# A change to a kernel

A Trainium2 kernel in raw Bass. Each change is traced through the code before it is run; then its result is given, and at the end why.

## The inputs

From the reference program:

~~~python
kernel_name = 'mk_adaln_d4_jaxref_r8_7a2975'
~~~

The reference program's inputs, by name, type and shape:

~~~text
L0_attn_x: float32 [8, 256, 128]
L0_attn_W_qkv: float32 [128, 384]
L0_attn_b_qkv: float32 [384]
L0_attn_W_out: float32 [128, 128]
L0_attn_b_out: float32 [128]
L0_ffn_norm1_w: float32 [128]
L0_ffn_norm2_w: float32 [128]
L0_ffn_Wq: float32 [128, 128]
L0_ffn_Wdkv: float32 [64, 128]
L0_ffn_Wuk: float32 [128, 64]
L0_ffn_Wuv: float32 [128, 64]
L0_ffn_Wo: float32 [128, 128]
L0_ffn_ln_g: float32 [64]
L0_ffn_ln_b: float32 [64]
L0_ffn_gate_w: float32 [4, 128]
L0_ffn_gate_b: float32 [4]
L0_ffn_W1: float32 [4, 512, 128]
L0_ffn_b1: float32 [4, 512]
L0_ffn_W2: float32 [4, 128, 512]
L0_ffn_b2: float32 [4, 128]
L0_c: float32 [8, 128]
L0_wmod: float32 [128, 768]
L1_attn_Wq: float32 [128, 128]
L1_attn_bq: float32 [128]
L1_attn_Wk: float32 [128, 128]
L1_attn_bk: float32 [128]
L1_attn_Wv: float32 [128, 128]
L1_attn_bv: float32 [128]
L1_attn_Wo: float32 [128, 128]
L1_attn_bo: float32 [128]
L1_attn_entropy_ema: float32 [16]
L1_attn_entropy_threshold: float32 [16]
L1_ffn_router_w: float32 [32, 128]
L1_ffn_router_bias: float32 [32]
L1_ffn_gate_w: float32 [32, 128, 128]
L1_ffn_up_w: float32 [32, 128, 128]
L1_ffn_down_w: float32 [32, 128, 128]
L1_ffn_sgate_w: float32 [512, 128]
L1_ffn_sup_w: float32 [512, 128]
L1_ffn_sdown_w: float32 [128, 512]
L1_c: float32 [8, 128]
L1_wmod: float32 [128, 768]
L2_attn_wq: float32 [128, 128]
L2_attn_bq: float32 [128]
L2_attn_wk: float32 [128, 128]
L2_attn_bk: float32 [128]
L2_attn_wv: float32 [128, 128]
L2_attn_bv: float32 [128]
L2_attn_wo: float32 [128, 128]
L2_attn_bo: float32 [128]
L2_ffn_proj: float32 [128, 16]
L2_ffn_C1: float32 [16, 64]
L2_ffn_Win1: float32 [129, 64]
L2_ffn_Wout1: float32 [512, 64]
L2_ffn_C2: float32 [16, 64]
L2_ffn_Win2: float32 [513, 64]
L2_ffn_Wout2: float32 [128, 64]
L2_c: float32 [8, 128]
L2_wmod: float32 [128, 768]
L3_attn_ln_gamma: float32 [128]
L3_attn_ln_beta: float32 [128]
L3_attn_w_qkv: float32 [128, 3072]
L3_attn_w_out: float32 [1024, 128]
L3_ffn_gate_w: float32 [1, 128, 8]
L3_ffn_experts: float32 [8, 128, 128]
L3_c: float32 [8, 128]
L3_wmod: float32 [128, 768]
~~~

## The kernel

This version passes the check below. Parts that the changes do not touch are left out, as marked.

~~~python
import numpy as np
from contextlib import ExitStack
import concourse.bass as bass
from concourse import mybir
F32 = mybir.dt.float32
BF16 = mybir.dt.bfloat16
I32 = mybir.dt.int32
ALU = mybir.AluOpType
ACT = mybir.ActivationFunctionType
AX = mybir.AxisListType
P = 128
B, S, D = 8, 256, 128
T = S // P
H = 16
HD = D // H
HPG = 2
NG = H // HPG
PARTS = 3
SLOTS = [(0, 0), (1, 0), (2, 0), (0, 1), (1, 1), (0, 2)]
ALI_ROWS = 2 * PARTS
HALF = NG // 2
EXPANDS = HPG * len(SLOTS)
# ... lines 23 to 31 left out
LN_EPS, RMS_EPS = 1e-5, 1e-6
# ... lines 33 to 46 left out
PHASES = ["l0_attn", "l0_ffn", "l1_attn", "l1_ffn", "l2_attn", "l2_ffn", "l3_attn", "l3_ffn", "l3_out"]
WEIGHED = PHASES[:-1]
# ... lines 49 to 54 left out
COLUMNS = {
# ... lines 56 to 70 left out
    at, out = 0, {}
# ... lines 72 to 76 left out
    def __init__(self, sem, per, passes=PASSES, before=0):
        self.sem, self.per = sem, per
        self.base = {}
        total = before
        for ph in PHASES:
# ... lines 82 to 85 left out
DVE_STEPS = {"l0_ffn": 25, "l1_attn": 181, "l1_ffn": 4, "l2_ffn": 3, "l3_attn": 7, "l3_out": 36}
FRONT_STEPS = {"l0_ffn": 41, "l1_attn": 20, "l3_attn": 64}
# ... lines 88 to 93 stand in the diff
GROUP = H // 2
PV_COLS = GROUP * (HD + 1)
UNITS = [("wide", 0, 0), ("wide", 0, 4), ("half", 0, 0), ("wide", 1, 8), ("wide", 1, 12), ("half", 1, 8)]
NU = len(UNITS)
class Tally:
    def __init__(self, sem, per):
        self.sem, self.per = sem, per
    def __call__(self, m, n):
        return m * self.per + n
def adaln_program(nc, x_in, c_in, const_in, ali_in, weights_in, out):
    ctx = ExitStack()
    with ctx:
# ... lines 106 to 118 left out
        def C(name, rows=P):
            at, n = consts_at[name]
            return const[0:rows, at:at + n]
        places = {ph: offsets(COLUMNS[ph]) for ph in WEIGHED}
        region = [sb(f"weights{i}", [P, max(places[ph][1] for ph in WEIGHED[i::2])]) for i in range(2)]
        def W(ph, name, rows=P):
# ... lines 125 to 129 left out
        identb = sb("identb", [P, P], BF16)
        future = sb("future", [P, P], BF16)
        future_t = sb("future_t", [P, P], BF16)
        minus_half = sb("minus_half", [P, B * T])
        xb = sb("xb", [P, T, D])
# ... lines 135 to 142 left out
        stats = sb("stats", [P, T, 6])
        moments = sb("moments", [P, T, 2])
        square = sb("square", [P, T])
        var = sb("var", [P, T])
        rstd = sb("rstd", [P, T])
# ... lines 148 to 160 left out
        V = sb("V", [P, T, H * HD3])
# ... lines 162 to 168 left out
        small = [sb(f"small{i}", [P, T * E1]) for i in range(10)]
# ... lines 170 to 174 left out
        part, span = (small[4][:, i * ROWS1:(i + 1) * ROWS1] for i in range(2))
# ... lines 176 to 184 left out
        def halves(buffer):
            axes = " ".join("abc"[:len(buffer.shape) - 1])
            return buffer.rearrange(f"p {axes} -> p ({axes})").bitcast(BF16).rearrange("p (j k) -> p j k", k=S)
# ... lines 188 to 199 left out
        parts = sb("parts", [P, 2 * PARTS, S], BF16)
        def pair(rows, of_query, of_key):
            first, last = PARTS - 1 - of_query, PARTS + of_key
            return parts[rows, first:last + 1:last - first, :]
# ... lines 204 to 208 left out
        def rows(first, n):
# ... lines 210 to 230 left out
        ps = ctx.enter_context(nc.psum_tensor("bank", [P, 8, 512], F32))
        pb = [ps[:, i, :] for i in range(8)]
        stacks = [stack] + [halves(big[:, 8 * i:8 * i + 8, :]).rearrange("p (g side) n -> p g side n", side=2) for i in range(2)]
        staging = rows(16, 16)
# ... lines 235 to 245 left out
        ones_f, ones_h = probs[0:PARTS * GROUP, 2, 0:S], probs[0:PARTS * GROUP, 2, 0:P].bitcast(BF16)
        nmax_t = nmax[:].rearrange("p h t -> p (h t)").rearrange("p (t h) -> p t h", t=T)
# ... lines 248 to 253 stand in the diff
        every = dict.fromkeys(PHASES, 1)
        attn = ("l0_ffn", "l1_attn", "l3_attn")
# ... lines 256 to 264 left out
        loaded = [once(f"weights_loaded_{ph}") for ph in WEIGHED]
        pass_done = signal("pass_done", **every)
        wide = ("l1_ffn", "l2_ffn", "l3_ffn")
# ... lines 268 to 288 left out
        ali_loaded, stacks_clear = once("ali_loaded"), once("stacks_clear")
# ... lines 290 to 298 left out
        norm_var, norm_rstd, normed_ready, norm_turned, norm_feat = (
            tally(n, 1) for n in ("norm_var", "norm_rstd", "normed_ready", "norm_turned", "norm_feat"))
        qk_psum, qk_taken, value_psum, value_taken, parts_split = (
            tally(n, 1) for n in ("qk_psum", "qk_taken", "value_psum", "value_taken", "parts_split"))
        stack_in = [tally(f"stack_in{u}", 16 * EXPANDS) for u in range(2)]
        score_psum, score_max, turned_psum, turned_exp, weighed_psum = (
            tally(n, NU) for n in ("score_psum", "score_max", "turned_psum", "turned_exp", "weighed_psum"))
        nmax_split, nmax_psum, nmax_taken, weighed_taken = (
# ... lines 307 to 354 left out
            return row.unsqueeze(1).to_broadcast([P, T, row.shape[1]])
        def score_banks(ph):
# ... lines 357 to 368 stand in the diff
            return slice(64 * (h % 2), 64 * (h % 2) + 64), h // 2
        def risen(e):
# ... lines 371 to 377 left out
        mix = rows(17, 1).rearrange("p (j e) -> p j e", e=E2)
        RANK_BANKS = (0, 1, 6, 7)
        def turned_input(ph):
            return front_n[:] if ph in ("l0_ffn", "l3_attn") else xb[:]
# ... lines 382 to 387 stand in the diff
            stage = staging.rearrange("p (g side n) -> p g side n", side=2, n=S)
            for i in range(HPG):
                at = 64 * i + STACK_ROWS
# ... lines 391 to 399 stand in the diff
                    if not first:
                        sp.wait_ge(scores_psum.sem, scores_psum(ph, b, (u - 1) * H // 2))
                    for i in range(HPG):
                        for slot, of in enumerate(SLOTS):
                            to = slice(64 * i + HD * slot, 64 * i + HD * slot + HD)
                            at = slice((2 * i + u) * HD * HALF, (2 * i + u + 1) * HD * HALF)
                            sp.dma_start(stack[to, u * HALF:(u + 1) * HALF], pair(at, *of)).then_inc(stacked[u].sem, 16)
            def expand_piped(ph):
                if ph == "l2_attn":
                    sp.wait_ge(stacks_clear, 9)
                    for st in stacks:
                        for i in range(HPG):
                            sp.dma_start(st[64 * i + MAX_ROW:64 * i + FULL_ROWS, :, 1, :], ones_h).then_inc(ali_loaded, 16)
                    sp.wait_ge(ali_loaded, 16 * HPG * (2 + STACKS))
                else:
                    sp.wait_ge(stacks_clear, 4)
# ... lines 416 to 430 stand in the diff
                    sp.wait_ge(pass_done.sem, pass_done(ph, 0, 1))
                    load(i + 1)
                if ph in PIPED:
                    expand_piped(ph)
                if ph in narrow_phases:
                    expand(ph, 0, ph == "l0_ffn")
                    with sp.Fori(0, B - 1) as b:
                        expand(ph, b + 1)
            sp.wait_ge(pass_done.sem, sum(PASSES.values()) + 1)
            sp.dma_start(out.rearrange("b (t p) d -> p (b t) d", p=P), x[:]).then_inc(stored, 16)
            sp.wait_ge(stored, 16)
        @block.gpsimd
        def _(pool):
            nc.gpsimd.memset(identb[:], 0.0).then_inc(masks_ready, 1)
            nc.gpsimd.memset(future[:], 0.0).then_inc(masks_ready, 1)
            nc.gpsimd.memset(future_t[:], 0.0).then_inc(masks_ready, 1)
# ... lines 447 to 454 left out
            def prepare(ph, b):
                for n in range(n_front_norm[ph]):
                    pool.wait_ge(front_var.sem, front_var(ph, b, n + 1))
                    nc.gpsimd.tensor_tensor(rstd[:], var[:], minus_half[:, 0:T], ALU.pow).then_inc(front_rstd.sem, 1)
            def finish(ph, b):
                pool.wait_ge(var_ready.sem, var_ready(ph, b, 1))
                nc.gpsimd.tensor_tensor(main_rstd[:], main_var[:], minus_half[:, 0:T], ALU.pow).then_inc(rstd_ready.sem, 1)
            linked = [0]
            def link(ins):
                linked[0] += 1
                ins.then_inc(link_pool, 1)
# ... lines 466 to 474 stand in the diff
                if m % B:
                    pool.wait_ge(nmax_psum.sem, nmax_psum(m - 1, u + 1))
                of = nmax_t[:, :, GROUP * u:GROUP * (u + 1)].rearrange("p t (a i) -> p t i a", i=HPG)
                to = nmax_parts[u].rearrange("p (t i r a) -> p t i r a", t=T, i=HPG, r=PARTS)
                link(nc.gpsimd.tensor_copy(to[:, :, :, 0, :], of))
                link(nc.gpsimd.tensor_tensor(nmax_rest, of, to[:, :, :, 0, :], ALU.subtract))
                link(nc.gpsimd.tensor_copy(to[:, :, :, 1, :], nmax_rest))
                link(nc.gpsimd.tensor_tensor(nmax_rest, nmax_rest, to[:, :, :, 1, :], ALU.subtract))
# ... lines 483 to 493 stand in the diff
                link(nc.gpsimd.tensor_tensor(qk_rest, qk_rest, part(1), ALU.subtract))
                nc.gpsimd.tensor_copy(part(2), qk_rest).then_inc(parts_split.sem, 1)
# ... lines 496 to 507 stand in the diff
                        for u in range(2):
# ... lines 509 to 525 stand in the diff
                    continue
                if ph in FRONT_STEPS:
# ... lines 528 to 537 left out
                for n in range(n_wide_norm[ph]):
                    pool.wait_ge(wide_var_ready.sem, wide_var_ready(ph, 0, n + 1))
                    nc.gpsimd.tensor_tensor(wide_rstd, wide_var, minus_half[:], ALU.pow).then_inc(wide_rstd_ready.sem, 1)
# ... lines 541 to 545 left out
        def _(pe):
            mm = nc.tensor.matmul
            def wide_front(ph, logits):
                pe.wait_ge(pass_done.sem, pass_done(ph, 0, 1))
# ... lines 550 to 590 left out
            def scores(ph, b, h, blocks):
                rows, g = rows_of(h)
                n_banks = len(score_banks(ph))
                bank = pb[score_banks(ph)[h % n_banks]]
# ... lines 595 to 685 left out
            def mod_piped(ph):
                pe.wait_ge(pass_done.sem, pass_done(ph, 0, 1))
# ... lines 688 to 692 left out
                pe.wait_ge(silu_spread, PIPED[ph] // B + 1)
                for b in range(B):
                    last = mm(scored[:, b * D:(b + 1) * D], silu_n[:, b, :], W(ph, "wmod")[:, 2 * D:3 * D], start=True, stop=True)
                last.then_inc(mod_psum, 1)
            def scores_piped(m, k):
                kind, u, h0 = UNITS[k]
                if k == 0:
# ... lines 700 to 711 stand in the diff
                kind, u, h0 = UNITS[k]
                if k % 3 == 0:
                    pe.wait_ge(nmax_in[u].sem, nmax_in[u](m + 1, 0))
                if m + k:
# ... lines 716 to 724 stand in the diff
                kind, u, h0 = UNITS[k]
                pe.wait_ge(turned_exp.sem, turned_exp(m, k + 1))
                if k == 0:
                    pe.wait_ge(value_taken.sem, value_taken(m, 1))
                if k % 3 == 0 and m % B:
                    pe.wait_ge(weighed_taken.sem, weighed_taken(m - 1, u + 1))
                n = S if kind == "wide" else P
                t = 0 if kind == "wide" else 1
                probs_k = turned_probs[(m * NU + k) % TURNS]
                for j in range(1024 // n):
                    h, c = h0 + j, column(j, n)
                    last = mm(pb[4 + u][0:PV_COLS, S - n:S], v_padded[m % 2][t][:, h * PV_COLS:(h + 1) * PV_COLS],
                              probs_k[:, c:c + n], start=k % 3 == 0 and j == 0, stop=k % 3 == 2 and j == GROUP - 1)
                last.then_inc(weighed_psum.sem, 1)
# ... lines 739 to 752 stand in the diff
                pe.wait_ge(mod_taken, 2 * (m // B) + 1)
                if m % B:
                    pe.wait_ge(qk_taken.sem, qk_taken(m - 1, 1))
                if m % B >= 3:
                    pe.wait_ge(value_taken.sem, value_taken(m - 3, 1))
                for t in range(T):
                    last = nc.tensor.transpose(pb[6][:, t * P:(t + 1) * P], xb[:, t, :], C("ident"))
                last.then_inc(norm_turned.sem, 1)
            def project_qk(ph, m):
                pe.wait_ge(norm_feat.sem, norm_feat(m, 1))
# ... lines 763 to 777 stand in the diff
                        at = (2 * t + u) * PV_COLS
                        last = nc.tensor.transpose(pb[7][:, at:at + PV_COLS], o_rows[u][:, t * P:(t + 1) * P], C("ident", PV_COLS)[:, 0:PV_COLS])
                last.then_inc(back_psum.sem, 1)
            def turn_tokens(m):
                pe.wait_ge(o_ready_n.sem, o_ready_n(m, 1))
                for t in range(T):
                    last = nc.tensor.transpose(pb[7][:, t * P:(t + 1) * P], o_tokens[:, t * D:(t + 1) * D], C("ident"))
                last.then_inc(o_psum_n.sem, 1)
            def project_out(ph, m):
                pe.wait_ge(o_feat_n.sem, o_feat_n(m, 1))
                for t in range(T):
# ... lines 789 to 822 stand in the diff
                mm(pb[0][:, S:2 * S], W(ph, "wqr"), next_feat[:], start=True, stop=True).then_inc(proj_psum.sem, 1)
# ... lines 824 to 1100 left out
        def _(dve):
# ... lines 1102 to 1222 left out
            def row_max(ph, b, h, blocks):
                dve.wait_ge(scores_psum.sem, scores_psum(ph, b, h + 1))
                bank = pb[score_banks(ph)[h % len(score_banks(ph))]]
# ... lines 1226 to 1279 left out
            def split_step(ph, b, n):
# ... lines 1281 to 1284 left out
                part = pair(slice(0, P), n // 2, n // 2)
# ... lines 1286 to 1290 left out
                else:
                    V_.tensor_copy(part, left).then_inc(parts_ready.sem, 1)
# ... lines 1293 to 1301 left out
            def intake_values(ph, b):
                dve.wait_ge(proj_psum.sem, proj_psum(ph, b, 2))
                V_.tensor_tensor(V[:, :, 0:D], tiles(pb[5][:, S:S + T * D]), both(W(ph, "bv")), ALU.add).then_inc(qkv_ready.sem, 1)
            def intake_values_and_ones(ph, b):
                dve.wait_ge(proj_psum.sem, proj_psum(ph, b, 2))
                v1 = V[:, :, 0:H * (HD + 1)].rearrange("p t (h d) -> p t h d", h=H)
                for t in range(T):
                    last = V_.tensor_tensor(v1[:, t, :, 0:HD], pb[5][:, S + t * D:S + (t + 1) * D].rearrange("p (h d) -> p h d", h=H),
# ... lines 1310 to 1312 left out
            def link(ins):
                linked[0] += 1
                ins.then_inc(link_dve, 1)
# ... lines 1316 to 1339 stand in the diff
                of = PIPED[ph] // B
                V_.tensor_copy(silu_n, silu_c[:, layer * B:(layer + 1) * B].unsqueeze(2).to_broadcast([P, B, P])).then_inc(silu_spread, 1)
                dve.wait_ge(mod_psum, 2 * of + 1)
                link(V_.tensor_copy(shift_n, pb[6][:, 0:B]))
                V_.tensor_scalar(scale_n, pb[6][:, B:2 * B], 1.0, None, ALU.add).then_inc(mod_taken, 1)
            def gates_piped(ph):
                dve.wait_ge(mod_psum, 2 * (PIPED[ph] // B) + 2)
                link(V_.tensor_scalar(mag_n, scored, -1.0, 0.25, ALU.mult, ALU.max))
                link(V_.tensor_scalar(two_n, scored, 0.0, 2.0, ALU.is_ge, ALU.mult))
                linkup()
                link(V_.tensor_tensor(mag_n, scored, mag_n, ALU.max))
                linkup()
                V_.scalar_tensor_tensor(gates_n, two_n, 1.0, mag_n, ALU.subtract, ALU.mult).then_inc(mod_taken, 1)
                dve.wait_ge(mod_taken, 2 * (PIPED[ph] // B) + 2)
            def max_piped(m, k):
                kind, u, h0 = UNITS[k]
# ... lines 1356 to 1359 left out
                to = nmax_t[:, t, h0:h0 + 1024 // n].rearrange("p (a i) -> p i a", i=HPG)
                V_.tensor_reduce(to, scored.rearrange("p (i a n) -> p i a n", i=HPG, n=n), AX.X, ALU.max, negate=True).then_inc(score_max.sem, 1)
            def intake_piped(ph, m):
                dve.wait_ge(qk_psum.sem, qk_psum(m, 1))
                if m % B:
                    dve.wait_ge(parts_split.sem, parts_split(m - 1, 1))
                V_.tensor_scalar(qk_compact[:, 0, :], pb[6][:, 0:S], W(ph, "bq"), HD ** -0.5, ALU.add, ALU.mult)
                V_.tensor_scalar(qk_compact[:, 1, :], pb[6][:, S:2 * S], W(ph, "bk"), None, ALU.add).then_inc(qk_taken.sem, 1)
            def values_piped(ph, m):
# ... lines 1369 to 1373 left out
                wide = GROUP * (PV_COLS + HD + 1)
# ... lines 1375 to 1380 left out
                last.then_inc(value_taken.sem, 1)
            def tokens_piped(m):
# ... lines 1383 to 1386 left out
                V_.tensor_tensor(o_tokens.rearrange("p (x d) -> p x d", d=HD), back[:, :, 0:HD],
                                 rinv_n.unsqueeze(2).to_broadcast([P, T * H, HD]), ALU.mult).then_inc(o_ready_n.sem, 1)
            def result_piped(ph, m):
# ... lines 1390 to 1393 left out
                link(V_.tensor_tensor(sum_b[:], sum_b[:], both(gates_n[:, b * D:(b + 1) * D]), ALU.mult))
                linkup()
                row = x[:, b * T:(b + 1) * T, :]
                V_.tensor_tensor(row, row, sum_b[:], ALU.add).then_inc(pass_done.sem, 1)
            def piped(ph):
                if ph == "l2_attn":
                    dve.wait_ge(pass_done.sem, pass_done(ph, 0, 1))
# ... lines 1401 to 1426 stand in the diff
                front_settle(ph, b)
            def rope(dst, bank, cos, sin, ph, b):
                rope_parts(bank, cos, sin, ph, b)
                return V_.tensor_tensor(dst, rope_c[:], rope_s[:], ALU.add)
            def l0_square(ph, b):
                front_settle(ph, b)
                for t in range(T):
                    front_step_of(V_.bn_stats(stats[:, t, :], xb[:, t, :]))
# ... lines 1435 to 1442 left out
                V_.tensor_scalar(var[:], square[:], RMS_EPS, None, ALU.add).then_inc(front_var.sem, 1)
# ... lines 1444 to 1454 left out
            def l0_latent_stats(ph, b):
# ... lines 1456 to 1462 left out
                V_.tensor_scalar(var[:], moments[:, :, 1], LN_EPS, None, ALU.add).then_inc(front_var.sem, 1)
# ... lines 1464 to 1489 left out
            def l0_ffn(b, following, ph="l0_ffn"):
# ... lines 1491 to 1525 left out
                step(V_.tensor_tensor(order, order, both(C("first")), ALU.mult))
# ... lines 1527 to 1531 left out
                for e in range(E0):
                    dve.wait_ge(expert_psum.sem, expert_psum(ph, b, e + 1))
                    settle(ph, b)
                    for t in range(T):
                        ins = V_.scalar_tensor_tensor(sum_b[:, t, :], pb[6 + e % 2][:, t * D:(t + 1) * D], pick[:, t, e:e + 1],
# ... lines 1537 to 2016 left out
            def l3_route():
# ... lines 2018 to 2024 left out
                rows = routes[:].rearrange("p t b e -> p (t b) e")
# ... lines 2026 to 2072 left out
            def l3_out(p, following, ph="l3_out"):
                count[0] = 0
                dve.wait_ge(pass_done.sem, pass_done(ph, p, 1))
# ... lines 2076 to 2079 left out
                for r in range(2):
                    dve.wait_ge(expert_psum.sem, expert_psum(ph, p, r + 1))
                    for e in range(E3):
                        for t in range(T):
                            o = pb[4 * r + 2 * t + e // 4][:, e % 4 * D:(e % 4 + 1) * D]
                            w, to = chosen[:, t, r, e:e + 1], pair_sum[:, r * T + t, :]
# ... lines 2086 to 2098 left out
            V_.memset(minus_half[:], -0.5).then_inc(fixed_ready, 1)
            dve.wait_ge(fixed_ready, 3)
# ... lines 2101 to 2108 stand in the diff
            V_.memset(gap[:], 0.0).then_inc(pass_done.sem, 1)
            dve.wait_ge(loaded[0], 16)
            piped("l0_attn")
            dve.wait_ge(loaded[1], 16)
            dve.wait_ge(pass_done.sem, pass_done("l0_ffn", 0, 1))
            V_.memset(stack, 0.0).then_inc(stacks_clear, 1)
            dve.wait_ge(stacks_clear, 5)
# ... lines 2116 to 2119 left out
            dve.wait_ge(loaded[2], 16)
# ... lines 2121 to 2125 left out
            dve.wait_ge(loaded[3], 16)
# ... lines 2127 to 2130 left out
            dve.wait_ge(loaded[4], 16)
            piped("l2_attn")
            dve.wait_ge(loaded[5], 16)
# ... lines 2134 to 2137 left out
            dve.wait_ge(loaded[6], 16)
# ... lines 2139 to 2142 left out
            dve.wait_ge(loaded[7], 16)
# ... lines 2144 to 2150 left out
        def _(act):
# ... lines 2152 to 2160 left out
            def take_front(ph, b, n=1, width=P):
                act.wait_ge(front_turned.sem, front_turned(ph, b, n))
                nc.scalar.activation(next_feat[0:width, :], pb[5][0:width, 0:T * P], ACT.Copy).then_inc(front_feat.sem, 1)
            def take_out(ph, b, n=1):
                act.wait_ge(turned.sem, turned(ph, b, n))
                nc.scalar.activation(feat[:], pb[1][:, 0:T * P], ACT.Copy).then_inc(feat_ready.sem, 1)
            def exp(ph, b, h, blocks, first=False):
# ... lines 2168 to 2172 left out
                bank = pb[score_banks(ph)[h % len(score_banks(ph))]]
# ... lines 2174 to 2184 left out
            def exp_piped(m, k):
# ... lines 2186 to 2191 left out
                nc.scalar.activation(turned_probs[n % TURNS], turned_scores, ACT.Exp).then_inc(turned_exp.sem, 1)
            def place_max(m, u):
# ... lines 2194 to 2200 stand in the diff
                    act.dma_start(stacks[m % STACKS][64 * i + MAX_ROW:64 * i + FULL_ROWS, u * HALF:(u + 1) * HALF, 0, :], of).then_inc(nmax_in[u].sem, 16)
            def take_weighed(m, u):
# ... lines 2203 to 2205 left out
                nc.scalar.activation(o_rows[u], pb[4 + u][0:PV_COLS, 0:S], ACT.Copy).then_inc(weighed_taken.sem, 1)
            def take_normed(m):
                act.wait_ge(norm_turned.sem, norm_turned(m, 1))
                if m % B >= FEATS:
                    act.wait_ge(value_psum.sem, value_psum(m - FEATS, 1))
                b = m % B
                nc.scalar.activation(feat_ring[:, m % FEATS, :], pb[6][:, 0:S], ACT.Identity,
                                     bias=shift_n[:, b:b + 1], scale=scale_n[:, b:b + 1]).then_inc(norm_feat.sem, 1)
            def take_tokens(m):
                act.wait_ge(o_psum_n.sem, o_psum_n(m, 1))
                if m % B:
# ... lines 2217 to 2240 stand in the diff
                take_front(ph, b, 2, 64)
            def l0_ffn(b, following, ph="l0_ffn"):
# ... lines 2243 to 2255 left out
            def l1_exps(ph, b, h):
                act.wait_ge(max_ready.sem, max_ready(ph, b, h + 1))
                bank = pb[score_banks(ph)[h % len(score_banks(ph))]]
# ... lines 2259 to 2349 left out
def shape_constants():
    out = {"ident": np.eye(P)}
    row = np.arange(P)
    out["first"] = np.tile(np.arange(E0, 0, -1.0), (P, 1))
# ... lines 2354 to 2358 left out
def alibi_rows():
    slope = (2.0 ** (-8.0 / H * (np.arange(H) + 1))).astype(np.float32)
    part = []
# ... lines 2362 to 2389 left out
def column(v):
    return by_dimension(v[None, :]).T
# ... lines 2392 to 2437 left out
    for i, ph in enumerate(WEIGHED):
# ... lines 2439 to 2445 left out
def side_by_side(cols, parts):
    at, n = offsets(cols)
    out = np.zeros((P, n), np.float32)
    for name, (first, width) in at.items():
        part = parts[name]
# ... lines 2451 to 2462 left out
    for ph in WEIGHED:
# ... lines 2464 to 2470 left out
~~~

## The check

Each version is built for the chip and then run in the instruction-level simulator with its race detector on. The run must end, and the outputs must be finite and agree with the reference within bounds. A version can fail by a data race, a semaphore race, a deadlock, NaN or inf, wrong values, a read of memory that it has not written, or a refusal by the build. The simulator fills memory that was never written with NaN and refuses most reads of bytes that still belong to an earlier tile.

## Change 1, to the kernel above

~~~diff
--- before.py
+++ after.py
@@ -88,6 +88,7 @@
 SELECT_STEPS = 150
 PIPED = {"l0_attn": 0, "l2_attn": B}
 STACKS, TURNS, FEATS = 3, 4, 4
+AHEAD = 3
 STACK_ROWS = HD * len(SLOTS)
 MAX_ROW = STACK_ROWS + ALI_ROWS
 FULL_ROWS = MAX_ROW + PARTS
@@ -248,6 +249,10 @@
         nmax_rest = small[1][:, 0:T * GROUP].rearrange("p (t i a) -> p t i a", t=T, i=HPG)
         nmax_parts = [small[0][:].bitcast(BF16)[:, u * 48:(u + 1) * 48] for u in range(2)]
         nmax_rows = [probsT[0:PARTS * GROUP, u, 0:P].bitcast(BF16) for u in range(2)]
+        norm_tiles = [small[4][:, 16 * i:16 * (i + 1)] for i in range(2)]
+        moments_n = [v[:, 0:2 * T].rearrange("p (t n) -> p t n", t=T) for v in norm_tiles]
+        var_n, rstd_n = [v[:, 4:4 + T] for v in norm_tiles], [v[:, 8:8 + T] for v in norm_tiles]
+        parts_n = [parts[:], halves(V[:, 1:2, 0:768].rearrange("p t (g n) -> p (t g) n", n=S))]
         shift_n, scale_n = small[2][:, 0:B], small[2][:, B:2 * B]
         rinv_n = small[3][:, 0:T * H]
         scored, turned_scores = (ps[:, i:i + 2, :].rearrange("p c n -> p (c n)") for i in (0, 2))
@@ -357,12 +362,23 @@
             return [2, 3, 4, 0] if ph == "l1_attn" else [2, 3, 4]
         CAUSAL = [(0, 0, 128), (1, 128, 256)]
         FULL = [(0, 0, 256), (1, 256, 256)]
+        def expand_half(queue, m, u):
+            for i in range(HPG):
+                for slot, of in enumerate(SLOTS):
+                    to = slice(64 * i + HD * slot, 64 * i + HD * slot + HD)
+                    at = slice((2 * i + u) * HD * HALF, (2 * i + u + 1) * HD * HALF)
+                    queue.dma_start(stacks[m % STACKS][to, u * HALF:(u + 1) * HALF], pair_of(m, at, *of)).then_inc(stack_in[u].sem, 16)
         def iterations(ph):
-            for n in range(-3, B + 1):
+            for n in range(-1, B + 1):
                 yield PIPED[ph] + n, lambda ahead: 0 <= n + ahead < B
         def stack_rows(m, h, n):
             i = h % HPG
             return stacks[m % STACKS][64 * i:64 * i + n, h // HPG]
+        def fronts(ph):
+            return range(PIPED[ph], PIPED[ph] + AHEAD)
+        def pair_of(m, rows, of_query, of_key):
+            first, last = PARTS - 1 - of_query, PARTS + of_key
+            return parts_n[m % 2][rows, first:last + 1:last - first, :]
         def column(j, n):
             return j % HPG * 512 + j // HPG * n
         def rows_of(h):
@@ -382,6 +398,10 @@
         @block.sync
         def _(sp):
             sp.dma_start(x[:], x_in.rearrange("b (t p) d -> p (b t) d", p=P)).then_inc(x_loaded, 16)
+            def load(i):
+                n = places[WEIGHED[i]][1]
+                sp.dma_start(region[i % 2][:, 0:n], weights_in[WEIGHED[i]]).then_inc(loaded[i], 16)
+            load(0)
             sp.dma_start(silu_c[:], c_in).then_inc(c_loaded, 16)
             sp.dma_start(const[:], const_in).then_inc(const_loaded, 16)
             sp.wait_ge(stacks_clear, 1)
@@ -391,9 +411,6 @@
                 sp.dma_start(stage[at:at + ALI_ROWS], ali_in[i].rearrange("r (g side n) -> r g side n", side=2, n=S)).then_inc(ali_loaded, 16)
             for i in range(HPG):
                 sp.dma_start(stage[64 * i + MAX_ROW:64 * i + FULL_ROWS, :, 1, :], ones_f).then_inc(ali_loaded, 16)
-            def load(i):
-                n = places[WEIGHED[i]][1]
-                sp.dma_start(region[i % 2][:, 0:n], weights_in[WEIGHED[i]]).then_inc(loaded[i], 16)
             def expand(ph, b, first=False):
                 sp.wait_ge(parts_ready.sem, parts_ready(ph, b, 1))
                 for u in range(2):
@@ -416,15 +433,10 @@
                 for b in range(B):
                     m = PIPED[ph] + b
                     sp.wait_ge(parts_split.sem, parts_split(m, 1))
-                    for u in range(2):
+                    for u in range(1 if b == 0 else 2):
                         if b >= STACKS:
                             sp.wait_ge(turned_psum.sem, turned_psum(m - STACKS, 3 * u + 3))
-                        for i in range(HPG):
-                            for slot, of in enumerate(SLOTS):
-                                to = slice(64 * i + HD * slot, 64 * i + HD * slot + HD)
-                                at = slice((2 * i + u) * HD * HALF, (2 * i + u + 1) * HD * HALF)
-                                sp.dma_start(stacks[m % STACKS][to, u * HALF:(u + 1) * HALF], pair(at, *of)).then_inc(stack_in[u].sem, 16)
-            load(0)
+                        expand_half(sp, m, u)
             load(1)
             for i, ph in enumerate(WEIGHED):
                 if 1 <= i < len(WEIGHED) - 1:
@@ -466,9 +478,9 @@
                 pool.wait_ge(link_pool, linked[0])
             def rstd_piped(m):
                 pool.wait_ge(norm_var.sem, norm_var(m, 1))
-                if m % B:
-                    pool.wait_ge(normed_ready.sem, normed_ready(m - 1, 1))
-                nc.gpsimd.tensor_tensor(rstd[:], var[:], minus_half[:, 0:T], ALU.pow).then_inc(norm_rstd.sem, 1)
+                if m % B >= 2:
+                    pool.wait_ge(normed_ready.sem, normed_ready(m - 2, 1))
+                nc.gpsimd.tensor_tensor(rstd_n[m % 2], var_n[m % 2], minus_half[:, 0:T], ALU.pow).then_inc(norm_rstd.sem, 1)
             def split_max(m, u):
                 k = 3 * u
                 pool.wait_ge(score_max.sem, score_max(m, k + 3))
@@ -483,11 +495,11 @@
                 nc.gpsimd.tensor_copy(to[:, :, :, 2, :], nmax_rest).then_inc(nmax_split.sem, 1)
                 pool.wait_ge(nmax_split.sem, nmax_split(m, u + 1))
             def split_qk(m):
-                part = lambda r: pair(slice(0, P), r, r)
+                part = lambda r: pair_of(m, slice(0, P), r, r)
                 pool.wait_ge(qk_taken.sem, qk_taken(m, 1))
-                if m % B:
+                if m % B >= 2:
                     for u in range(2):
-                        pool.wait_ge(stack_in[u].sem, stack_in[u](m, 0))
+                        pool.wait_ge(stack_in[u].sem, stack_in[u](m - 1, 0))
                 link(nc.gpsimd.tensor_copy(part(0), qk_compact))
                 link(nc.gpsimd.tensor_tensor(qk_rest, qk_compact, part(0), ALU.subtract))
                 link(nc.gpsimd.tensor_copy(part(1), qk_rest))
@@ -496,12 +508,7 @@
                 pool.wait_ge(parts_split.sem, parts_split(m, 1))
             def prepare_piped(ph):
                 if ph == "l0_attn":
-                    pool.wait_ge(ali_loaded, 16 * HPG * 2)
-                    nc.gpsimd.tensor_copy(stacks[2].rearrange("p g side n -> p (g side n)"), staging).then_inc(stacks_clear, 1)
                     pool.wait_ge(stacks_clear, 4)
-                else:
-                    pool.wait_ge(pass_done.sem, pass_done(ph, 0, 1))
-                    nc.gpsimd.memset(stacks[2], 0.0).then_inc(stacks_clear, 1)
                 for i in range(2):
                     for t in range(T):
                         link(nc.gpsimd.memset(v_padded[i][t][:, 0:H * PV_COLS], 0.0))
@@ -509,17 +516,24 @@
                             at = u * GROUP * PV_COLS
                             nc.gpsimd.memset(v_padded[i][t][:, at + HD:at + GROUP * PV_COLS:PV_COLS + HD + 1], 1.0).then_inc(pad_clear, 1)
             def piped(ph):
-                rstd_piped(PIPED[ph])
+                if ph == "l2_attn":
+                    pool.wait_ge(pass_done.sem, pass_done(ph, 0, 1))
+                    nc.gpsimd.memset(stacks[2], 0.0).then_inc(stacks_clear, 1)
+                for m in fronts(ph):
+                    if m == PIPED[ph]:
+                        rstd_piped(m)
+                    rstd_piped(m + 1)
+                    split_qk(m)
                 prepare_piped(ph)
                 for m, there in iterations(ph):
                     if there(0):
                         split_max(m, 1)
+                    if there(4):
+                        rstd_piped(m + 4)
                     if there(1):
                         split_max(m + 1, 0)
-                    if there(3):
+                    if m >= PIPED[ph] and there(3):
                         split_qk(m + 3)
-                    if there(4):
-                        rstd_piped(m + 4)
             for ph in WEIGHED:
                 if ph in PIPED:
                     piped(ph)
@@ -700,12 +714,16 @@
                     pe.wait_ge(mod_taken, 2 * (m // B) + 2)
                 if k % 3 == 0:
                     pe.wait_ge(stack_in[u].sem, stack_in[u](m + 1, 0))
-                pe.wait_ge(score_max.sem, score_max(m, k)) if m + k else None
+                if m + k:
+                    pe.wait_ge(score_max.sem, score_max(m, k))
                 n = S if kind == "wide" else P
                 for j in range(1024 // n):
-                    at = stack_rows(m, h0 + j, MAX_ROW)
+                    c, at = column(j, n), stack_rows(m, h0 + j, MAX_ROW)
+                    mm(scored[:, c:c + n], at[:, 0, n - P:n], at[:, 1, 0:n], start=True, stop=False)
+            def mask_scores(m, k):
+                n = S if UNITS[k][0] == "wide" else P
+                for j in range(1024 // n):
                     c = column(j, n)
-                    mm(scored[:, c:c + n], at[:, 0, n - P:n], at[:, 1, 0:n], start=True, stop=False)
                     last = mm(scored[:, c + n - P:c + n], identb[:], future[:], start=False, stop=True)
                 last.then_inc(score_psum.sem, 1)
             def turned_scores_piped(m, k):
@@ -716,9 +734,12 @@
                     pe.wait_ge(turned_exp.sem, turned_exp(m, k))
                 n = S if kind == "wide" else P
                 for j in range(1024 // n):
-                    at = stack_rows(m, h0 + j, FULL_ROWS)
+                    c, at = column(j, n), stack_rows(m, h0 + j, FULL_ROWS)
+                    mm(turned_scores[:, c:c + n], at[:, 1, S - n:S - n + P], at[:, 0, S - n:S], start=True, stop=False)
+            def mask_turned(m, k):
+                n = S if UNITS[k][0] == "wide" else P
+                for j in range(1024 // n):
                     c = column(j, n)
-                    mm(turned_scores[:, c:c + n], at[:, 1, S - n:S - n + P], at[:, 0, S - n:S], start=True, stop=False)
                     last = mm(turned_scores[:, c:c + P], identb[:], future_t[:], start=False, stop=True)
                 last.then_inc(turned_psum.sem, 1)
             def weigh_piped(m, k):
@@ -739,14 +760,17 @@
             def turn_max(m, u):
                 pe.wait_ge(nmax_split.sem, nmax_split(m, u + 1))
                 if u == 1:
-                    pe.wait_ge(nmax_taken.sem, nmax_taken(m, 1))
-                elif m % B:
-                    pe.wait_ge(nmax_taken.sem, nmax_taken(m - 1, 2))
+                    bank = pb[7]
                     if m % B >= 2:
                         pe.wait_ge(result_taken.sem, result_taken(m - 2, 1))
+                else:
+                    bank = pb[6]
+                    pe.wait_ge(qk_taken.sem, qk_taken(min(m + 2, m // B * B + B - 1), 1))
+                    if m % B:
+                        pe.wait_ge(value_taken.sem, value_taken(m - 1, 1))
                 rows = PARTS * GROUP
                 for t in range(T):
-                    last = mm(pb[7][0:rows, t * P:(t + 1) * P], nmax_parts[u][:, t * rows:(t + 1) * rows], identb[:], start=True, stop=True)
+                    last = mm(bank[0:rows, t * P:(t + 1) * P], nmax_parts[u][:, t * rows:(t + 1) * rows], identb[:], start=True, stop=True)
                 last.then_inc(nmax_psum.sem, 1)
             def turn_normed(m):
                 pe.wait_ge(normed_ready.sem, normed_ready(m, 1))
@@ -763,15 +787,16 @@
                 f = feat_ring[:, m % FEATS, :]
                 mm(pb[6][:, 0:S], W(ph, "wq"), f, start=True, stop=True)
                 mm(pb[6][:, S:2 * S], W(ph, "wk"), f, start=True, stop=True).then_inc(qk_psum.sem, 1)
-            def project_values(ph, m, latest):
-                pe.wait_ge(qk_taken.sem, qk_taken(latest, 1))
+            def project_values(ph, m):
+                pe.wait_ge(nmax_taken.sem, nmax_taken(m, 1))
                 for t in range(T):
                     last = mm(pb[6][:, t * D:(t + 1) * D], feat_ring[:, m % FEATS, t * P:(t + 1) * P], W(ph, "wv"), start=True, stop=True)
                 last.then_inc(value_psum.sem, 1)
-            def turn_back(m, last_taken):
+            def turn_back(m):
                 pe.wait_ge(weighed_taken.sem, weighed_taken(m, 2))
-                pe.wait_ge(nmax_taken.sem, nmax_taken(last_taken, 2))
-                if m % B:
+                if m % B < B - 1:
+                    pe.wait_ge(nmax_taken.sem, nmax_taken(m + 1, 2))
+                elif m % B:
                     pe.wait_ge(result_taken.sem, result_taken(m - 1, 1))
                 for t in range(T):
                     for u in range(2):
@@ -789,34 +814,40 @@
                     last = mm(pb[7][:, S + t * D:S + (t + 1) * D], feat[:, t * P:(t + 1) * P], W(ph, "wo"), start=True, stop=True)
                 last.then_inc(result_psum.sem, 1)
             def piped(ph):
-                end = PIPED[ph] + B - 1
                 mod_piped(ph)
+                for m in fronts(ph):
+                    turn_normed(m)
+                    project_qk(ph, m)
                 for m, there in iterations(ph):
                     for k in range(NU):
-                        if k == 1 and there(0):
-                            turn_max(m, 1)
                         if there(0):
                             turned_scores_piped(m, k)
                         if there(1):
                             scores_piped(m + 1, k)
+                        if there(0):
+                            mask_turned(m, k)
+                        if there(1):
+                            mask_scores(m + 1, k)
                         if k == 0 and there(-1):
                             weigh_piped(m - 1, NU - 1)
                         if k and there(0):
                             weigh_piped(m, k - 1)
-                        if k == 1 and there(3):
+                        if k == 0 and there(0):
+                            turn_max(m, 1)
+                        if m >= PIPED[ph] and k == 1 and there(3):
                             turn_normed(m + 3)
+                        if k == 1 and there(-1):
+                            turn_back(m - 1)
+                        if m >= PIPED[ph] and k == 2 and there(3):
+                            project_qk(ph, m + 3)
                         if k == 2 and there(-1):
-                            turn_back(m - 1, min(m, end))
-                        if k == 2 and there(3):
-                            project_qk(ph, m + 3)
+                            turn_tokens(m - 1)
+                        if k == 3 and there(1):
+                            turn_max(m + 1, 0)
                         if k == 3 and there(-1):
-                            turn_tokens(m - 1)
-                        if k == 4 and there(1):
-                            project_values(ph, m + 1, min(m + 3, end))
-                        if k == 4 and there(-1):
                             project_out(ph, m - 1)
                         if k == 5 and there(1):
-                            turn_max(m + 1, 0)
+                            project_values(ph, m + 1)
             def l0_queries(ph, b):
                 pe.wait_ge(front_feat.sem, front_feat(ph, b, 1))
                 mm(pb[0][:, 0:S], W(ph, "wq"), next_feat[:], start=True, stop=True)
@@ -1316,24 +1347,24 @@
             def linkup():
                 dve.wait_ge(link_dve, linked[0])
             def stats_piped(m):
-                j = m % B * T
-                if m % B:
-                    dve.wait_ge(normed_ready.sem, normed_ready(m - 1, 1))
+                j, to = m % B * T, moments_n[m % 2]
+                if m % B >= 2:
+                    dve.wait_ge(normed_ready.sem, normed_ready(m - 2, 1))
                 for t in range(T):
                     link(V_.bn_stats(stats[:, t, :], x[:, j + t, :]))
                 linkup()
                 link(V_.memset(gap[:], 0.0))
                 for t in range(T):
-                    link(V_.bn_aggr(moments[:, t, :], stats[:, t, :]))
+                    link(V_.bn_aggr(to[:, t, :], stats[:, t, :]))
                 linkup()
-                V_.tensor_scalar(var[:], moments[:, :, 1], LN_EPS, None, ALU.add).then_inc(norm_var.sem, 1)
+                V_.tensor_scalar(var_n[m % 2], to[:, :, 1], LN_EPS, None, ALU.add).then_inc(norm_var.sem, 1)
             def norm_piped(m):
                 j = m % B * T
                 dve.wait_ge(norm_rstd.sem, norm_rstd(m, 1))
                 if m % B:
                     dve.wait_ge(norm_turned.sem, norm_turned(m - 1, 1))
                 for t in range(T):
-                    last = V_.tensor_scalar(xb[:, t, :], x[:, j + t, :], moments[:, t, 0:1], rstd[:, t:t + 1], ALU.subtract, ALU.mult)
+                    last = V_.tensor_scalar(xb[:, t, :], x[:, j + t, :], moments_n[m % 2][:, t, 0:1], rstd_n[m % 2][:, t:t + 1], ALU.subtract, ALU.mult)
                 last.then_inc(normed_ready.sem, 1)
             def mod_piped(ph):
                 layer = PHASES.index(ph) // 2
@@ -1401,26 +1432,36 @@
                     V_.memset(stacks[0], 0.0).then_inc(stacks_clear, 1)
                     V_.memset(stacks[1], 0.0).then_inc(stacks_clear, 1)
                     V_.memset(ones_h, 1.0).then_inc(stacks_clear, 1)
-                stats_piped(PIPED[ph])
+                first = PIPED[ph]
+                stats_piped(first)
                 mod_piped(ph)
+                stats_piped(first + 1)
+                for m in fronts(ph):
+                    norm_piped(m)
+                    stats_piped(m + 2)
+                    if ph == "l0_attn" and m == first:
+                        dve.wait_ge(ali_loaded, 16 * HPG * 2)
+                        V_.tensor_copy(stacks[0].rearrange("p g side n -> p (g side n)"), staging).then_inc(stacks_clear, 1)
+                    intake_piped(ph, m)
+                    if ph == "l0_attn" and m == first:
+                        V_.tensor_copy(stacks[2].rearrange("p g side n -> p (g side n)"), staging).then_inc(stacks_clear, 1)
+                gates_piped(ph)
                 for m, there in iterations(ph):
-                    if m == PIPED[ph] - 2:
-                        gates_piped(ph)
                     for k in range(NU):
-                        if k == 3 and there(-1):
+                        if k == 2 and there(-1):
                             tokens_piped(m - 1)
-                        if k == 5 and there(-1):
+                        if m >= first and k == 3 and there(3):
+                            intake_piped(ph, m + 3)
+                        if k == 4 and there(-1):
                             result_piped(ph, m - 1)
                         if there(1):
                             max_piped(m + 1, k)
-                        if k == 0 and there(3):
+                        if m >= first and k == 0 and there(3):
                             norm_piped(m + 3)
-                        if k == 3 and there(3):
-                            intake_piped(ph, m + 3)
                         if k == 5 and there(1):
                             values_piped(ph, m + 1)
-                    if there(4):
-                        stats_piped(m + 4)
+                    if m >= first and there(5):
+                        stats_piped(m + 5)
             def rope_parts(bank, cos, sin, ph, b):
                 front_step_of(V_.tensor_tensor(rope_c[:], bank[:, 0:S], W(ph, cos), ALU.mult))
                 front_step_of(V_.tensor_tensor(rope_s[:], bank[:, S:2 * S], W(ph, sin), ALU.mult))
@@ -2101,8 +2142,6 @@
             link(V_.memset(ones_f, 1.0))
             linkup()
             V_.memset(staging, 0.0).then_inc(stacks_clear, 1)
-            dve.wait_ge(ali_loaded, 16 * HPG * 2)
-            V_.tensor_copy(stacks[0].rearrange("p g side n -> p (g side n)"), staging).then_inc(stacks_clear, 1)
             dve.wait_ge(x_loaded, 16)
             dve.wait_ge(silu_done, 1)
             dve.wait_ge(const_loaded, 16)
@@ -2194,7 +2233,7 @@
                 act.wait_ge(nmax_psum.sem, nmax_psum(m, u + 1))
                 if m % B:
                     act.wait_ge(nmax_in[u].sem, nmax_in[u](m, 0))
-                nc.scalar.activation(nmax_rows[u], pb[7][0:PARTS * GROUP, 0:S], ACT.Copy).then_inc(nmax_taken.sem, 1)
+                nc.scalar.activation(nmax_rows[u], pb[6 + u][0:PARTS * GROUP, 0:S], ACT.Copy).then_inc(nmax_taken.sem, 1)
                 act.wait_ge(nmax_taken.sem, nmax_taken(m, u + 1))
                 for i in range(HPG):
                     of = nmax_rows[u][i * PARTS * HALF:(i + 1) * PARTS * HALF, :]
@@ -2217,24 +2256,32 @@
                     act.wait_ge(result_psum.sem, result_psum(m - 1, 1))
                 nc.scalar.activation(feat[:], pb[7][:, 0:T * P], ACT.Copy).then_inc(o_feat_n.sem, 1)
             def piped(ph):
-                if ph == "l0_attn":
-                    act.wait_ge(ali_loaded, 16 * HPG * 2)
-                    nc.scalar.activation(stacks[1].rearrange("p g side n -> p (g side n)"), staging, ACT.Copy).then_inc(stacks_clear, 1)
+                for m in fronts(ph):
+                    take_normed(m)
+                    if m == PIPED[ph]:
+                        if ph == "l0_attn":
+                            act.wait_ge(ali_loaded, 16 * HPG * 2)
+                            nc.scalar.activation(stacks[1].rearrange("p g side n -> p (g side n)"), staging, ACT.Copy).then_inc(stacks_clear, 1)
+                            act.wait_ge(stacks_clear, 4)
+                        else:
+                            act.wait_ge(ali_loaded, 16 * HPG * (2 + STACKS))
+                        act.wait_ge(parts_split.sem, parts_split(m, 1))
+                        expand_half(act, m, 1)
                 for m, there in iterations(ph):
                     for k in range(NU):
-                        if k == 2 and there(3):
+                        if m >= PIPED[ph] and k == 2 and there(3):
                             take_normed(m + 3)
-                        if k == 4 and there(-1):
+                        if k == 3 and there(-1):
                             take_tokens(m - 1)
                         if there(0):
                             exp_piped(m, k)
                         if k == 0 and there(-1):
                             take_weighed(m - 1, 1)
-                        if k == 1 and there(0):
+                        if k == 0 and there(0):
                             place_max(m, 1)
                         if k == 3 and there(0):
                             take_weighed(m, 0)
-                        if k == 5 and there(1):
+                        if k == 3 and there(1):
                             place_max(m + 1, 0)
             def l0_front(b, ph="l0_ffn"):
                 take_front(ph, b)
~~~

### Trace

**Step 1. The diff in order.**
- `AHEAD = 3` is added.
- `norm_tiles` in `small[4]` give two-deep `moments_n`, `var_n`, `rstd_n`. `parts_n` adds a second bf16 buffer in `V[:, 1:2, 0:768]`.
- `expand_half` takes a queue. `iterations` starts at n = -1 instead of -3. `fronts` gives three items.
- SP: `load(0)` moves up. `expand_piped` leaves u = 1 of b = 0 to ACT.
- Pool: `rstd_piped` and `split_qk` wait two items back. The `stacks[2]` copy leaves Pool. A fronts loop is added.
- PE: data and mask matmuls are separated. `turn_max` for u = 0 moves to bank 6. Waits of `project_values` and `turn_back` change, and the schedule shifts.
- DVE: stats and norm are double-buffered, with a fronts loop. It now fills `stacks[0]` and `stacks[2]`.
- ACT: `place_max` reads `pb[6 + u]`. A fronts loop issues `expand_half(act, m, 1)`.

**Step 2. `stacks_clear`.** The staging memset gives 1. DVE gives two copies and ACT one, so 4 is reached only when all are done. The `stack` memset after `piped("l0_attn")` gives 5. In l2, three DVE memsets and one Pool memset give 9, as SP requires. ACT's l2 path waits for `ali_loaded` 16·2·5, which follows SP's wait for 9. The counts close.

**Step 3. Can the fronts start?** For m = 0, DVE runs `norm_piped(0)`, PE turns it, ACT takes it, PE projects, and DVE runs `intake_piped(0)` and then fills `stacks[2]`. ACT waits for 4 only after `take_normed(0)`, so the chain moves. Pool needs `norm_var(1)`, which DVE raises before `norm_piped(0)`. DVE supplies stats 0, 1, 2, 3, 4. No cycle appears.

**Step 4. Bank 6.** At n = 0, `turn_normed(3)` waits `value_taken(0, 1)`, and `project_qk(3)` follows. `turn_max(1, 0)` waits `qk_taken(3, 1)` and `value_taken(0, 1)`. `project_values(1)` waits `nmax_taken(1, 1)`. At the end of the phase, `min(m + 2, m // B * B + B - 1)` caps at item 7. Each writer waits for the last reader, so bank 6 closes.

**Step 5. Bank 7.** `turn_max(m, 1)` waits `result_taken(m - 2, 1)`. `turn_back(m - 1)` at k = 1 waits `nmax_taken(m, 2)`. Its 4·72 = 288 columns reach into the result half, but `result_taken(m - 2)` is inherited through `turn_max`. For item 7 it waits `result_taken(6)` directly. This closes too.

**Step 6. The second parts buffer.** 768 fp32 words become 1536 bf16 elements, or 6 rows of 256, which matches `parts`. Whether `v_padded` overlaps `V` stands in lines left out.

**Step 7. Do expansions of two items now share a semaphore in flight?** Each `stack_in[u]` item adds 16·12 = 192. Formerly `split_qk(m)` waited `stack_in[u](m, 0)` for every m after the first. All of item m-1 had therefore landed before item m was split and issued. Now the wait exists only for `m % B >= 2` and asks for `stack_in[u](m - 1, 0)`.

By hand:
- After `parts_split(0, 1)`, ACT issues item 0, u = 1: 12 DMAs on `stack_in[1]`.
- `split_qk(1)` has no `stack_in` wait. It needs `qk_taken(1)`, which depends on ACT's `take_normed(1)`. That follows ACT's issue of the DMAs but not their completion.
- SP waits `parts_split(1, 1)` and issues item 1, u = 0 and u = 1. For b = 1 there is no `turned_psum` wait. These DMAs also raise `stack_in[1]`.
- PE in `scores_piped(0, 3)` waits `stack_in[1](1, 0)` = 192.

Nothing orders ACT's item-0 completions before SP's item-1 completions. The Trainium skill's DMA page says that engines finish independently, and that two DMAs in flight on one semaphore let a wait pass on the later one's increments. The 192 can be a mixture of both items. Pool's `split_qk(2)` waits for the same 192 before overwriting `parts_n[0]`, so it is exposed as well.

**Step 8. Does it persist?** `split_qk(3)` waits for 384, which covers items 0 and 1, while item 2 may be in flight and adds to the same count. PE's wait of 384 for item 1 can equally be met by item 2's increments. In `expand_piped` the `turned_psum` wait protects the stack three items back and does not order neighbouring completions. This stays open in every middle trip.

**Step 9. Pool's count of `norm_rstd`.** The fronts call `rstd_piped` for 0, 1, 2 and 3. At n = -1, `if there(4): rstd_piped(m + 4)` has no `m >= PIPED[ph]` guard. Since -1 + 4 = 3, item 3 is done again. The phase raises `norm_rstd` nine times for eight items.

Within l0, is a stale `rstd_n` read? `norm_piped(m + 3)` in iteration m follows `values_piped(m)`. That depends, through `project_values`, `place_max` and `turn_max`, on Pool's `split_max(m, 0)`, which follows `rstd_piped(m + 3)` in Pool's program. The surplus is mostly masked there.

**Step 10. The surplus in l2.** For m = 8, DVE waits `norm_rstd(8, 1)` = 9, already met by l0. `norm_piped(8)` may then read `rstd_n[0]` before Pool's `rstd_piped(8)` writes it. DVE's `mod_psum` wait comes from PE and gives no order with Pool. The read is unordered with the write on every schedule, and if early it takes leftover `small[4]` bytes. This correction matters: the extra count is harmless early and a real data race later.

**Step 11. Split matmul groups.** `scored` covers banks 0 and 1. At width 256 each bank holds two groups, and both starts now precede both masks. A later `start` clears the whole bank's written bits, but the order also matters for what follows it. On the page's rule, the first group's mask column is then overwritten by `future` if its bit is clear. With `start=True` on column 0 and then on column 256 of one bank, the mask at columns 128:256 with `start=False` finds clear bits and overwrites the scores instead of adding. The former code put each mask before the next start. On a chip this gives wrong scores deterministically, in wide and half units alike, and `turned_scores` shares it.

**Step 12. Weighing.** Three faults stand. The bit clearing in step 11 is certain on every schedule: on a chip `mask_scores(0, 0)` in iteration n = -1 already replaces the diagonal block of the first head in each bank by mask values alone. The shared `stack_in` count is a semaphore race, possible in l0. The surplus `norm_rstd` is a data race in l2. The matmul fault needs no particular timing and changes finite values: the lost scores feed both the maxima and the exponentials. Mask values are finite or saturating, and the turned path loses blocks too, so the result should be finite and wrong. Ranked by certainty, wrong values lead, with the semaphore race next.

Verdict before the run: it gives wrong values (chance of passing: 3 in 100).

### Result

The version failed with a semaphore race.

~~~text
SemaphoreRace: Pool (I-670) waits for semaphore $162 stack_in0 >= 192, which can be met by SP (I-64) (incremented it to 16), SP (I-65) (incremented it to 32), SP (I-66) (incremented it to 48), SP (I-67) (incremented it to 64), SP (I-68) (incremented it to 80), SP (I-69) (incremented it to 96), SP (I-70) (incremented it to 112), SP (I-71) (incremented it to 128), SP (I-72) (incremented it to 144), SP (I-73) (incremented it to 160), SP (I-74) (incremented it to 176), SP (I-75) (incremented it to 192) and also by SP (I-66) (incremented it to 48), SP (I-67) (incremented it to 64), SP (I-68) (incremented it to 80), SP (I-69) (incremented it to 96), SP (I-70) (incremented it to 112), SP (I-71) (incremented it to 128), SP (I-72) (incremented it to 144), SP (I-73) (incremented it to 160), SP (I-74) (incremented it to 176), SP (I-75) (incremented it to 192), SP (I-77) (incremented it to 208), SP 
~~~

## Trying a fix

Steps 7 and 8 found it: Pool's 192 on `stack_in0` is `split_qk(2)`. SP I-64 to I-75 expand item 0; from I-77 item 1 adds to the count. The message is cut. SP now waits before each later item. Steps 9 to 11 also hold; their lines are mended.

~~~diff
--- before.py
+++ after.py
@@ -437,4 +437,6 @@
                         if b >= STACKS:
                             sp.wait_ge(turned_psum.sem, turned_psum(m - STACKS, 3 * u + 3))
+                        if b:
+                            sp.wait_ge(stack_in[u].sem, stack_in[u](m, 0))
                         expand_half(sp, m, u)
             load(1)
@@ -529,5 +531,5 @@
                     if there(0):
                         split_max(m, 1)
-                    if there(4):
+                    if m >= PIPED[ph] and there(4):
                         rstd_piped(m + 4)
                     if there(1):
@@ -720,5 +722,5 @@
                 for j in range(1024 // n):
                     c, at = column(j, n), stack_rows(m, h0 + j, MAX_ROW)
-                    mm(scored[:, c:c + n], at[:, 0, n - P:n], at[:, 1, 0:n], start=True, stop=False)
+                    mm(scored[:, c:c + n], at[:, 0, n - P:n], at[:, 1, 0:n], start=j < HPG, stop=False)
             def mask_scores(m, k):
                 n = S if UNITS[k][0] == "wide" else P
@@ -736,5 +738,5 @@
                 for j in range(1024 // n):
                     c, at = column(j, n), stack_rows(m, h0 + j, FULL_ROWS)
-                    mm(turned_scores[:, c:c + n], at[:, 1, S - n:S - n + P], at[:, 0, S - n:S], start=True, stop=False)
+                    mm(turned_scores[:, c:c + n], at[:, 1, S - n:S - n + P], at[:, 0, S - n:S], start=j < HPG, stop=False)
             def mask_turned(m, k):
                 n = S if UNITS[k][0] == "wide" else P
~~~

Item m's increments now follow all counted ones of item m-1, also where ACT issued item 0's second half. SP waits only for DMAs already due, so no cycle arises. `norm_rstd` rises eight times a phase. One `start` per bank lets later heads overwrite clear bits and masks add. Left are the simulator's handling of those starts and overlaps of `V`, `small[4]` or `staging` in left-out lines. Chance of passing: 66 in 100.

The patched version stopped with an error in the simulator.

~~~text
RuntimeError: I-1453: start=False matmul into bank outside an open accumulation group in that PSUM bank (none started, already stopped, or the data belongs to another group): missing start=True?
~~~

### A second try, on top of the first

The run no longer shows the `stack_in0` race, but the try's `start=j < HPG` fell short. I-1453 is a `start=False` matmul with no open group of its own. At width 256, `column` puts j = 0 and j = 2 in one bank, at columns 0 and 256, so the start of j = 0 does not open the columns of j = 2; which of the printed matmuls I-1453 is cannot be told from the message. `start=True` for all, with masks later, is step 11's fault: the second start clears the first's bits. Width 128 has four such groups a bank. Each mask has to follow its own data before the next start in that bank. Splitting off `mask_scores` and `mask_turned` is therefore the faulty part, and both are folded back; the rest of the schedule stays.

~~~diff
--- before.py
+++ after.py
@@ -722,9 +722,5 @@
                 for j in range(1024 // n):
                     c, at = column(j, n), stack_rows(m, h0 + j, MAX_ROW)
-                    mm(scored[:, c:c + n], at[:, 0, n - P:n], at[:, 1, 0:n], start=j < HPG, stop=False)
-            def mask_scores(m, k):
-                n = S if UNITS[k][0] == "wide" else P
-                for j in range(1024 // n):
-                    c = column(j, n)
+                    mm(scored[:, c:c + n], at[:, 0, n - P:n], at[:, 1, 0:n], start=True, stop=False)
                     last = mm(scored[:, c + n - P:c + n], identb[:], future[:], start=False, stop=True)
                 last.then_inc(score_psum.sem, 1)
@@ -738,9 +734,5 @@
                 for j in range(1024 // n):
                     c, at = column(j, n), stack_rows(m, h0 + j, FULL_ROWS)
-                    mm(turned_scores[:, c:c + n], at[:, 1, S - n:S - n + P], at[:, 0, S - n:S], start=j < HPG, stop=False)
-            def mask_turned(m, k):
-                n = S if UNITS[k][0] == "wide" else P
-                for j in range(1024 // n):
-                    c = column(j, n)
+                    mm(turned_scores[:, c:c + n], at[:, 1, S - n:S - n + P], at[:, 0, S - n:S], start=True, stop=False)
                     last = mm(turned_scores[:, c:c + P], identb[:], future_t[:], start=False, stop=True)
                 last.then_inc(turned_psum.sem, 1)
@@ -827,8 +819,4 @@
                         if there(1):
                             scores_piped(m + 1, k)
-                        if there(0):
-                            mask_turned(m, k)
-                        if there(1):
-                            mask_scores(m + 1, k)
                         if k == 0 and there(-1):
                             weigh_piped(m - 1, NU - 1)
~~~

Each head again starts its columns, adds its mask and stops before another head starts in that bank, as in the version that passed. Each call still raises `score_psum` or `turned_psum` once, and the order of waits does not change, so no cycle arises. The waits on `stack_in` and the guarded `rstd_piped` stay. The remaining risk is an overlap of `V`, `small[4]` or `staging` in left-out lines. Chance of passing: 77 in 100.

The patched version passed the check.

The pass shows the reported race gone; the patched version was not run on a chip. The second cause is wrong that "the start of j = 0 does not open the columns of j = 2": on a chip that start clears the written bits of the whole bank, so the data of j = 2 overwrite and the masks add. The split as such is therefore not the faulty part. The likely reason for the refusal is that the first mask's `stop=True` closed the bank's group. One stop per bank might have kept the split. Against the first try, folding the masks back only meets the simulator's rule; against change 1 it also removes the fault of step 11. Given up are that split and the overlap of neighbouring expansions on one semaphore. The `norm_rstd` guard was not tested alone.

## Why change 1 failed

The deciding rule comes from the Trainium skill's DMA page: engines finish independently, and increments of a second DMA in flight can meet the first one's wait. Before the change, `if m % B:` with `stack_in[u](m, 0)` made each split wait for all earlier items, so SP could not issue item m before they had landed. Without that, Pool can overwrite `parts_n[0]` while DMAs still read it, on a chip too.

The second fault is one of accumulation groups. By the Trainium skill's PSUM page, a start clears the written bits of the whole bank in the quadrants written, so one start per bank is right for separated masks. The simulator also wants a group open in the bank for these `start=False` matmuls. With `start=j < HPG`, the mask of j = 0 still carried `stop=True`, and the mask of j = 2 in the same bank came after it. That fits the message's "already stopped", but the message lists other reasons too and does not name the matmul, so this is inferred. On a chip the stop flag has no observable effect, so that refusal is the check's bookkeeping, while a start for each head with the masks later would have lost the scores under the masks there.

The trace in hindsight. Steps 7 and 8 reached the reported race, including Pool's wait in `split_qk(2)`. Step 12 went wrong. It ranked wrong values first because they are certain, and called the race only possible. The missing order between items 0 and 1 is fixed by the program, and the message reports it at a wait near the start.

Step 11 stands by the PSUM page, though no run showed its wrong values: the first stopped at the race, and the first try had already changed the starts. That try moved the starts and left the stops, and it was refused. The patched version puts each mask back behind its own data, which avoids both faults.

Steps 9 and 10 also hold on the printed lines: item 3 is run twice, and `norm_rstd` is one too high when l2 begins. The guard `m >= PIPED[ph]` removes the surplus. Step 10's "on every schedule" describes the missing order; a harmful early read would depend on timing, and no run showed one.

To carry over. When a wait that kept DMA batches on one semaphore apart is relaxed to reach one item further back, check that the later batch's increments are still ordered after the increments that each wait counts, or after the wait itself. In the forecast, rank a missing order the checker meets at an early wait above finite wrong values seen only at the final comparison. When matmuls that share a PSUM bank are regrouped, look at the start and the stop together. Where they write the same quadrants, as here, let each group finish before the next one starts in that bank, or let interleaved groups on disjoint columns share one start on the bank's first matmul; for the simulator the stop then probably belongs on the last.
